# A change to a kernel

A Trainium2 kernel in raw Bass. Each change is traced through the code before it is run; then its result is given, and at the end why.

## The inputs

From the reference program:

~~~python
kernel_name = 'mk_audio_tower_d1_tok_aud1d512_r4_9e9fda'
~~~

The reference program's inputs, by name, type and shape:

~~~text
x: float32 [64, 5000]
L0_tok_weight: float32 [16, 5000, 128]
L0_tok_bias: float32 [16, 128]
L0_tok_mask: float32 [5000, 128]
L0_ffn_gate_w: float32 [8, 128]
L0_ffn_gate_b: float32 [8]
L0_ffn_sw1: float32 [2, 512, 128]
L0_ffn_sb1: float32 [2, 512]
L0_ffn_sw2: float32 [2, 128, 512]
L0_ffn_sb2: float32 [2, 128]
L0_ffn_rw1: float32 [8, 512, 128]
L0_ffn_rb1: float32 [8, 512]
L0_ffn_rw2: float32 [8, 128, 512]
L0_ffn_rb2: float32 [8, 128]
~~~

## The kernel

This version passes the check below. Lines that stand in the diff are not repeated here, as marked.

~~~python
import concourse.bass as bass
from concourse import mybir
from contextlib import ExitStack
F32 = mybir.dt.float32
F32R = mybir.dt.float32r
ALU = mybir.AluOpType
ACT = mybir.ActivationFunctionType
AX = mybir.AxisListType
# ... lines 9 to 17 stand in the diff
TOK = B * E
TILES = TOK // P
HALF = TOK // 2
NS, NR = 2, 8
NX = NS + NR
FF = 512
FB = FF // P
WX = FF + FB * P
# ... lines 26 to 32 stand in the diff
            return ctx.enter_context(nc.sbuf_tensor(name, shape, dt))
        def sem(name):
# ... lines 35 to 46 stand in the diff
        h_rows = sb("h_rows", [P, TILES, P])
        h_cols = sb("h_cols", [P, B, E])
        h_tok = sb("h_tok", [P, TILES, P])
        hn = sb("hn", [P, TILES, P])
        xn = sb("xn", [P, TILES, P])
        xn_cols = sb("xn_cols", [P, TILES, P])
        sq = sb("sq", [P, TILES, P])
        ex = sb("ex", [P, TILES, P])
        attn = sb("attn", [P, TILES, P])
        h2 = sb("h2", [P, TILES, P])
        t_tok = h_rows
        t_cols = sb("t_cols", [P, TOK])
        t_hi = sb("t_hi", [P, TOK], F32R)
        t_lo = sb("t_lo", [P, TOK], F32R)
# ... lines 61 to 68 stand in the diff
        g_sum = sb("g_sum", [P, 2, TILES])
        cmp_ge = sb("cmp_ge", [P, TILES, NR * NR])
        cmp_gt = sb("cmp_gt", [P, TILES, NR * NR])
        rank = sb("rank", [P, 3, TILES, NR])
        cw = sb("cw", [P, TILES, NR])
        cw_cols = sb("cw_cols", [NR, TOK])
        one_rows = sb("one_rows", [NS, TOK])
        cw_dram = nc.dram_tensor("cw_dram", [NX, TOK], F32, kind="Internal").ap()
        w_raw = sb("w_raw", [P, 2, WX + XB])
        bias_now = sb("bias_now", [P, 2, XB])
        w_hi = sb("w_hi", [P, 2, WX], F32R)
        w_lo = sb("w_lo", [P, 2, WX], F32R)
        over = ring[:, :, :].rearrange("p r c -> p (r c)")
        act = over[:, 0:2 * FB * HALF].rearrange("p (s c) -> p s c", s=2)
        act_hi = sb("act_hi", [P, 2, FB * HALF], F32R)
        act_lo = sb("act_lo", [P, 2, FB * HALF], F32R)
        cwb = over[:, 2 * FB * HALF:2 * FB * HALF + 2 * TOK].rearrange("p (s c) -> p s c", s=2)
        part = sb("part", [P, 2, HALF])
        acc = sb("acc", [P, TOK])
# ... lines 88 to 102 stand in the diff
        htok_copied = sem("htok_copied")
        dve_link = sem("dve_link")
        base_ready = sem("base_ready")
# ... lines 106 to 112 stand in the diff
        sq_done = sem("sq_done")
        ex_done = sem("ex_done")
# ... lines 115 to 121 stand in the diff
        logits_done = sem("logits_done")
        g_shifted = sem("g_shifted")
        g_exped = sem("g_exped")
        cw_ready = sem("cw_ready")
        cwT_done = sem("cwT_done")
        cw_copied = sem("cw_copied")
        cw_stored = sem("cw_stored")
        w_loaded = [sem("w_loaded0"), sem("w_loaded1")]
        w_rounded = sem("w_rounded")
        w_split = sem("w_split")
# ... lines 132 to 138 stand in the diff
        acc_done = sem("acc_done")
        yT_done = sem("yT_done")
        y_ready = sem("y_ready")
        out_stored = sem("out_stored")
        block = ctx.enter_context(nc.Block())
        def after(eng, s, value):
            if not isinstance(value, int) or value > 0:
                eng.wait_ge(s, value)
        def turns(eng, body):
            body(0)
            with eng.Fori(1, NX // 2 - 1) as i:
                body(i)
            body(NX // 2 - 1)
        @block.sync
        def _(eng):
            eng.dma_start(rest_tile[:, :], rest).then_inc(rest_loaded, 16)
            for r in range(RING):
                eng.dma_start(ring[:, r, :], tiles[r]).then_inc(tile_loaded[r], 16)
            with eng.Fori(1, LOOPS) as i:
                for r in range(RING):
                    eng.wait_ge(chunk_used, RING * i + (r + 1 - RING))
                    eng.dma_start(ring[:, r, :], tiles[bass.ds(RING * i + r, 1)].rearrange("a p c -> (a p) c"))\
# ... lines 161 to 174 stand in the diff
                    after(eng, part_ready, 2 * x - 2)
# ... lines 176 to 184 stand in the diff
                eng.dma_start(out.rearrange("(t p) d -> p t d", p=P)[:, 4 * q:4 * q + 4, :],
                              y[:, 4 * q:4 * q + 4, :]).then_inc(out_stored, 16)
            eng.wait_ge(out_stored, 32)
        @block.gpsimd
        def _(eng):
            eng.memset(one_rows[:, :], 1.0).then_inc(const_step, 1)
            eng.memset(ident[:, :], 0.0)
            eng.memset(block_mask[:, :], 1.0)
# ... lines 193 to 200 stand in the diff
                              base=0, pattern=[[-1, P]], channel_multiplier=1)
            bm = block_mask[:, :].rearrange("p (n e) -> p n e", e=E)
            eng.affine_select(out=bm, in_=bm, compare_op=ALU.is_ge, fill=0.0, base=0,
                              pattern=[[-E, P // E], [0, E]], channel_multiplier=1).then_inc(const_step, 1)
            eng.affine_select(out=lower[:, :, :], in_=lower[:, :, :], compare_op=ALU.is_gt, fill=0.0, base=0,
                              pattern=[[1, NR], [-1, NR]], channel_multiplier=0)
# ... lines 207 to 270 stand in the diff
            eng.wait_ge(g_shifted, 1)
            eng.activation(g_ex[:, :, :], g_sh[:, :, :], ACT.Exp).then_inc(g_exped, 1)
            def gelu(i, j):
                k = 4 * i + j
                after(eng, act_split, 2 * k - 2)
# ... lines 276 to 287 stand in the diff
                               .then_inc(cw_copied, 1)
            turns(eng, turn)
        @block.vector
        def _(eng):
            links = [0]
            def link(ins):
                links[0] += 1
# ... lines 295 to 302 stand in the diff
            with eng.Fori(0, LOOPS) as i:
                for r in range(RING):
                    eng.wait_ge(tile_loaded[r], 16 * i + 16)
                    apply_mask(ring[:, r, :], P, 0, E).then_inc(masked, 1)
            for r in range(TAIL):
                eng.wait_ge(tile_loaded[r], 16 * LOOPS + 16)
                if r < TAIL - 1:
# ... lines 310 to 321 stand in the diff
                                banks[3][:, :].rearrange("p (h l b) -> p l b h", h=4, l=2)[:, el])\
                   .then_inc(hT_copied[1], 1)
            def norm_stats(n, src, ready):
                for t in range(TILES):
                    if t % 4 == 0:
                        eng.wait_ge(ready, t // 4 + 1)
                    s = eng.bn_stats(stats[:, n, t, :], src(t))
                link(s)
                for t in range(TILES):
                    s = eng.bn_aggr(mv[:, n, t, :], stats[:, n, t, :])
                link(s)
            norm_stats(0, lambda t: h_tok[:, t, :], htok_copied)
# ... lines 334 to 346 stand in the diff
                m = block_mask[:, :].rearrange("p (o d) -> p o d", o=1).to_broadcast([P, 4, P])
                eng.tensor_tensor(attn[:, 4 * q:4 * q + 4, :], ex[:, 4 * q:4 * q + 4, :], m, ALU.mult)\
                   .then_inc(attn_ready, 1)
            for q in range(2):
                eng.wait_ge(ctx_done, q + 1)
                link(eng.reciprocal(g_sum[:, 0, 4 * q:4 * q + 4], banks[4 + q][:, 0:4]))
                for t in range(4 * q, 4 * q + 4):
                    s = eng.scalar_tensor_tensor(out=h2[:, t, :], in0=banks[2 + q][:, (t % 4) * P:(t % 4 + 1) * P],
                                                 scalar=g_sum[:, 0, t:t + 1], in1=h_tok[:, t, :],
                                                 op0=ALU.mult, op1=ALU.add)
                s.then_inc(h2_ready, 1)
# ... lines 358 to 366 stand in the diff
                link(eng.tensor_copy(t_hi[:, cols], t_cols[:, cols]))
# ... lines 368 to 374 stand in the diff
            def router():
                eng.wait_ge(g_exped, 1)
                other = g_ex[:, :, :].rearrange("p t (o e) -> p t o e", o=1).to_broadcast([P, TILES, NR, NR])
                own = g_ex[:, :, :].rearrange("p t (e o) -> p t e o", o=1).to_broadcast([P, TILES, NR, NR])
                four = lambda a: a.rearrange("p t (e f) -> p t e f", f=NR)
                eng.tensor_tensor(four(cmp_gt[:, :, :]), other, own, ALU.is_gt)
                link(eng.tensor_tensor(four(cmp_ge[:, :, :]), other, own, ALU.is_ge))
                link(eng.tensor_tensor(cmp_ge[:, :, :], cmp_ge[:, :, :], cmp_gt[:, :, :], ALU.subtract))
                low = lower[:, :, :].rearrange("p e (o f) -> p o (e f)", o=1).to_broadcast([P, TILES, NR * NR])
                link(eng.tensor_tensor(cmp_ge[:, :, :], cmp_ge[:, :, :], low, ALU.mult))
                link(eng.tensor_tensor(cmp_ge[:, :, :], cmp_ge[:, :, :], cmp_gt[:, :, :], ALU.add))
                eng.tensor_reduce(g_sum[:, 0, :], g_ex[:, :, :], AX.X, ALU.add)
                link(eng.tensor_reduce(rank[:, 0, :, :], four(cmp_ge[:, :, :]), AX.X, ALU.add))
                eng.reciprocal(g_sum[:, 1, :], g_sum[:, 0, :])
                link(eng.tensor_scalar(rank[:, 1, :, :], rank[:, 0, :, :], 2.0, None, ALU.is_lt))
                link(eng.tensor_tensor(rank[:, 2, :, :], rank[:, 1, :, :], g_ex[:, :, :], ALU.mult))
                eng.tensor_tensor(cw[:, :, :], rank[:, 2, :, :], per_tile(g_sum[:, 1, :]), ALU.mult)\
# ... lines 392 to 403 stand in the diff
                k = 4 * i + j
                s = j // 2
                eng.wait_ge(down_done, k + 1)
                eng.wait_ge(cwb_loaded[s], 16 * i + 16)
                after(eng, acc_done, k - 1)
                eng.scalar_tensor_tensor(out=part[:, j % 2, :], in0=banks[4 + j % 2][:, :],
                                         scalar=bias_now[:, s, FB:XB],
# ... lines 411 to 419 stand in the diff
                        split_act(i + 1, 0)
                    weigh(i, j)
            turns(eng, turn)
            for q in range(2):
                eng.wait_ge(yT_done, q + 1)
                eng.tensor_tensor(y[:, 4 * q:4 * q + 4, :], banks[6 + q][:, :].rearrange("p (t d) -> p t d", d=P),
                                  h2[:, 4 * q:4 * q + 4, :], ALU.add).then_inc(y_ready, 1)
        @block.tensor
# ... lines 428 to 435 stand in the diff
            for q in range(2):
                chunk(rest_tile, REST, q, True, False)
            with eng.Fori(0, LOOPS) as i:
                for r in range(RING):
                    eng.wait_ge(masked, RING * i + (r + 1))
                    for q in range(2):
                        mm = chunk(ring[:, r, :], P, q, False, False)
                    mm.then_inc(chunk_used, 1)
            for r in range(TAIL):
                for q in range(2):
                    last = r == TAIL - 1
                    eng.wait_ge(masked, RING * LOOPS + r + 1 + (q if last else 0))
                    mm = chunk(ring[:, r, :], P, q, False, last)
                    if last:
                        mm.then_inc(h_summed, 1)
            def transposes(dst, src, q, done):
                for n in range(4):
                    mm = eng.transpose(dst[:, n * P:(n + 1) * P], src(4 * q + n), ident[:, :])
# ... lines 454 to 467 stand in the diff
                for n in range(4):
                    t = 4 * q + n
# ... lines 470 to 476 stand in the diff
                    t = 4 * q + n
                    eng.matmul(banks[2 + q][:, n * P:(n + 1) * P], attn[:, t, :], hn[:, t, :], start=True, stop=True)
# ... lines 479 to 500 stand in the diff
                    after(eng, gelu_done, FB * k + (fb + 1 - FB))
                    wh, wl = (w[:, s, fb * P:(fb + 1) * P] for w in (w_hi, w_lo))
                    eng.matmul(banks[fb][:, :], wh, t_hi[:, cols], start=True, stop=False)
                    eng.matmul(banks[fb][:, :], wh, t_lo[:, cols], start=False, stop=False)
                    eng.matmul(banks[fb][:, :], wl, t_hi[:, cols], start=False, stop=True).then_inc(up_done, 1)
# ... lines 506 to 511 stand in the diff
                        eng.wait_ge(act_split, 2 * k + (fb // 2 + 1))
                    cols = slice(fb * HALF, (fb + 1) * HALF)
                    wh, wl = (w[:, s, FF + fb * P:FF + (fb + 1) * P] for w in (w_hi, w_lo))
                    o = banks[4 + j % 2][:, :]
                    eng.matmul(o, wh, act_hi[:, j % 2, cols], start=(fb == 0), stop=False)
                    eng.matmul(o, wh, act_lo[:, j % 2, cols], start=False, stop=False)
                    mm = eng.matmul(o, wl, act_hi[:, j % 2, cols], start=False, stop=(fb == FB - 1))
                mm.then_inc(down_done, 1)
            up(0, 0)
            def turn(i):
                for j in range(4):
                    if j < 3:
# ... lines 524 to 530 stand in the diff
                                               ident[:, :])
                            if t % 4 == 3:
                                mm.then_inc(cwT_done, 1)
                    down(i, j)
            turns(eng, turn)
            eng.wait_ge(cw_copied, 2)
            for q in range(2):
                eng.wait_ge(acc_done, 2 * NX - 1 + q)
                transposes(banks[6 + q], lambda t: acc[:, t * P:(t + 1) * P], q, yT_done)
def kernel(x, L0_tok_weight, L0_tok_bias, L0_tok_mask, L0_ffn_gate_w, L0_ffn_gate_b, L0_ffn_sw1, L0_ffn_sb1,
           L0_ffn_sw2, L0_ffn_sb2, L0_ffn_rw1, L0_ffn_rb1, L0_ffn_rw2, L0_ffn_rb2):
    import numpy as np
    import concourse.bacc as bacc
    from concourse.bass_utils import run_bass_kernel_spmd
# ... lines 545 to 552 stand in the diff
    b2 = np.concatenate([np.asarray(L0_ffn_sb2), np.asarray(L0_ffn_rb2)])
# ... lines 554 to 561 stand in the diff
        "gate_b": c(np.asarray(L0_ffn_gate_b).reshape(1, NR)),
    }
    nc = bacc.Bacc("TRN2", target_bir_lowering=False, num_devices=1)
    args = [nc.dram_tensor(f"{n}_dram", a.shape, F32, kind="ExternalInput").ap() for n, a in arrays.items()]
    args.append(nc.dram_tensor("out_dram", (TOK, P), F32, kind="ExternalOutput").ap())
    build(nc, *args)
    r = run_bass_kernel_spmd(nc, [{f"{n}_dram": a for n, a in arrays.items()}], core_ids=[0])
    return r.results[0]["out_dram"].reshape(B, E, P)
~~~

## The check

Each version is built for the chip and then run in the instruction-level simulator with its race detector on. The run must end, and the outputs must be finite and agree with the reference within bounds. A version can fail by a data race, a semaphore race, a deadlock, NaN or inf, wrong values, a read of memory that it has not written, or a refusal by the build. The simulator fills memory that was never written with NaN and refuses most reads of bytes that still belong to an earlier tile. The race detector takes semaphore waits and drains, with what follows from them, as order. Queue order serves between TensorE's matmuls and transposes, except in the row-tile case below; on another engine it does not order a compute instruction's write after an earlier compute instruction's read, whatever the distance. It also counts as data races, when nothing orders them, two engines on one PSUM bank and 32-partition quadrant, reads included; two matmuls from different row tiles of one tiling mode into one bank and quadrant; and two Pool instructions in which different Q7 cores both read or both write the same 16 partitions, the cores being counted from each operand's start partition. A wait on an engine's compute instruction covers its earlier compute instructions. Most reads of SBUF or PSUM bytes last written under another tensor's name are refused, padding included.

## Change 1, to the kernel above

~~~diff
--- before.py
+++ after.py
@@ -9,9 +9,10 @@
 P = 128
 B, E, G = 64, 16, 5000
 CHUNKS = G // P
-REST = G - CHUNKS * P
+REST = G - CHUNKS * P + 1
 WCOLS = E * P
-TCOLS = WCOLS + P + B
+W0 = P + B
+TCOLS = W0 + WCOLS
 RING = 6
 LOOPS = CHUNKS // RING
 TAIL = CHUNKS - LOOPS * RING
@@ -26,7 +27,7 @@
 XB = FB + 1
 LN_EPS = 1e-05
 NORM_EPS = 1e-12
-def build(nc, tiles, rest, tok_bias, experts, gate_w, gate_b, out):
+def build(nc, tiles, rest, experts, gate_w, gate_b, out):
     ctx = ExitStack()
     with ctx:
         def sb(name, shape, dt=F32):
@@ -35,12 +36,10 @@
             return ctx.enter_context(nc.semaphore(name))
         ring = sb("ring", [P, RING, TCOLS])
         rest_tile = sb("rest_tile", [REST, TCOLS])
-        bias_rows = sb("bias_rows", [P, TILES, P])
         ident = sb("ident", [P, P])
         block_mask = sb("block_mask", [P, P])
         lower = sb("lower", [P, NR, NR])
         ones = sb("ones", [P, P])
-        half_power = sb("half_power", [P, 2, TILES])
         gate_w_sb = sb("gate_w_sb", [P, NR])
         gate_b_sb = sb("gate_b_sb", [1, NR])
         zeros = sb("zeros", [P, XB])
@@ -61,8 +60,8 @@
         stats = sb("stats", [P, 2, TILES, 6])
         mv = sb("mv", [P, 2, TILES, 2])
         base = sb("base", [P, 3, TILES])
-        root = sb("root", [P, 3, TILES])
-        small = sb("small", [P, 4, TILES])
+        root = sb("root", [P, 4, TILES])
+        small = sb("small", [P, 6, TILES])
         g_max = sb("g_max", [P, TILES])
         g_sh = sb("g_sh", [P, TILES, NR])
         g_ex = sb("g_ex", [P, TILES, NR])
@@ -88,15 +87,15 @@
         y = sb("y", [P, TILES, P])
         banks = [ctx.enter_context(nc.psum_tensor(f"bank{n}", [P, 512], F32)) for n in range(8)]
         tile_loaded = [sem(f"tile_loaded{r}") for r in range(RING)]
+        last_loaded = sem("last_loaded")
         rest_loaded = sem("rest_loaded")
         rest_masked = sem("rest_masked")
         masked = sem("masked")
         chunk_used = sem("chunk_used")
         h_summed = sem("h_summed")
-        bias_loaded = sem("bias_loaded")
         gate_loaded = sem("gate_loaded")
         const_step = sem("const_step")
-        h_added = sem("h_added")
+        h_evacuated = [sem("h_evacuated0"), sem("h_evacuated1")]
         hT_done = sem("hT_done")
         hT_copied = [sem("hT_copied0"), sem("hT_copied1")]
         htok_done = sem("htok_done")
@@ -106,7 +105,7 @@
         root_ready = sem("root_ready")
         scales_ready = sem("scales_ready")
         hn_ready = sem("hn_ready")
-        xn_ready = sem("xn_ready")
+        xn_ready = [sem("xn_ready0"), sem("xn_ready1")]
         xnT_done = sem("xnT_done")
         xnT_copied = sem("xnT_copied")
         gram_done = sem("gram_done")
@@ -115,7 +114,7 @@
         attn_ready = sem("attn_ready")
         ctx_done = sem("ctx_done")
         h2_ready = sem("h2_ready")
-        t_ready = sem("t_ready")
+        t_ready = [sem("t_ready0"), sem("t_ready1")]
         tT_done = sem("tT_done")
         t_copied = sem("t_copied")
         t_split = sem("t_split")
@@ -132,7 +131,7 @@
         cwb_loaded = [sem("cwb_loaded0"), sem("cwb_loaded1")]
         up_done = sem("up_done")
         gelu_done = sem("gelu_done")
-        act_rounded = sem("act_rounded")
+        act_rounded = [sem("act_rounded0"), sem("act_rounded1")]
         act_split = sem("act_split")
         down_done = sem("down_done")
         part_ready = sem("part_ready")
@@ -161,14 +160,17 @@
                        .then_inc(tile_loaded[r], 16)
             for r in range(TAIL):
                 eng.wait_ge(chunk_used, RING * (LOOPS - 1) + r + 1)
-                eng.dma_start(ring[:, r, :], tiles[RING * LOOPS + r]).then_inc(tile_loaded[r], 16)
+                if r < TAIL - 1:
+                    eng.dma_start(ring[:, r, :], tiles[RING * LOOPS + r]).then_inc(tile_loaded[r], 16)
+                else:
+                    cut = W0 + WCOLS // 2
+                    eng.dma_start(ring[:, r, 0:cut], tiles[CHUNKS - 1, :, 0:cut]).then_inc(tile_loaded[r], 16)
+                    eng.dma_start(ring[:, r, cut:], tiles[CHUNKS - 1, :, cut:]).then_inc(last_loaded, 16)
             for x in range(2):
                 eng.dma_start(w_raw[:, x, :], experts[x]).then_inc(w_loaded[x], 16)
             eng.wait_ge(const_step, 1)
             eng.dma_start(cw_dram[0:NS, :], one_rows[:, :]).then_inc(cw_stored, 16)
-            eng.wait_ge(cw_copied, 2)
-            eng.dma_start(cw_dram[NS:NX, :], cw_cols[:, :]).then_inc(cw_stored, 16)
-            eng.wait_ge(cw_stored, 32)
+            eng.wait_ge(cw_stored, 16)
             def turn(i):
                 for s in range(2):
                     x = 2 * i + s
@@ -176,9 +178,13 @@
                     eng.dma_start(cwb[:, s, :], cw_dram[bass.ds(x, 1), :].to_broadcast([P, TOK]))\
                        .then_inc(cwb_loaded[s], 16)
                     if not isinstance(i, int) or i < NX // 2 - 1:
-                        eng.wait_ge(w_split, x + 1)
+                        eng.wait_ge(w_split, 2 * x + 2)
                         eng.dma_start(w_raw[:, s, :], experts[bass.ds(x + 2, 1)].rearrange("a p c -> (a p) c"))\
                            .then_inc(w_loaded[s], 16)
+                if isinstance(i, int) and i == 0:
+                    eng.wait_ge(cw_copied, 2)
+                    eng.dma_start(cw_dram[NS:NX, :], cw_cols[:, :]).then_inc(cw_stored, 16)
+                    eng.wait_ge(cw_stored, 32)
             turns(eng, turn)
             for q in range(2):
                 eng.wait_ge(y_ready, q + 1)
@@ -193,8 +199,6 @@
             eng.memset(lower[:, :, :], 1.0)
             eng.memset(ones[:, :], 1.0)
             eng.memset(zeros[:, :], 0.0)
-            eng.memset(half_power[:, 0, :], -0.5)
-            eng.memset(half_power[:, 1, :], 0.5)
             eng.memset(acc[:, :], 0.0).then_inc(const_step, 1)
             eng.wait_ge(const_step, 2)
             eng.affine_select(out=ident[:, :], in_=ident[:, :], compare_op=ALU.not_equal, fill=1.0,
@@ -207,64 +211,83 @@
             eng.wait_ge(const_step, 3)
             eng.affine_select(out=bm, in_=bm, compare_op=ALU.is_ge, fill=0.0, base=E - 1,
                               pattern=[[E, P // E], [0, E]], channel_multiplier=-1).then_inc(const_step, 1)
-            def split_weights(s, x):
-                eng.wait_ge(w_loaded[s], 8 * (x - s) + 16 if isinstance(x, int) else 8 * x + (16 - 8 * s))
-                after(eng, down_done, 2 * x - 2)
-                eng.tensor_tensor(bias_now[:, s, :], w_raw[:, s, WX:], zeros[:, :], ALU.add)
-                eng.tensor_copy(w_hi[:, s, :], w_raw[:, s, 0:WX]).then_inc(w_rounded, 1)
-                eng.wait_ge(w_rounded, x + 1)
-                eng.tensor_tensor(w_lo[:, s, :], w_raw[:, s, 0:WX], w_hi[:, s, :].bitcast(F32), ALU.subtract)\
+            def low_parts(part, s, x):
+                eng.wait_ge(w_rounded, 2 * x + (part + 1))
+                b, cols = (slice(0, FB), slice(FB, XB))[part], slice(part * FF, (part + 1) * FF)
+                eng.tensor_tensor(bias_now[:, s, b], w_raw[:, s, WX + b.start:WX + b.stop], zeros[:, b], ALU.add)
+                eng.tensor_tensor(w_lo[:, s, cols], w_raw[:, s, cols], w_hi[:, s, cols].bitcast(F32), ALU.subtract)\
                    .then_inc(w_split, 1)
             for x in range(2):
-                split_weights(x, x)
-            eng.wait_ge(base_ready, 1)
-            eng.tensor_tensor(root[:, 0, :], base[:, 0, :], half_power[:, 0, :], ALU.pow)
-            eng.tensor_tensor(root[:, 1, :], base[:, 1, :], half_power[:, 1, :], ALU.pow).then_inc(root_ready, 1)
-            eng.wait_ge(root_ready, 1)
-            eng.wait_ge(htok_copied, 2)
-            for t in range(TILES):
-                eng.tensor_scalar(hn[:, t, :], h_tok[:, t, :], mv[:, 0, t, 0:1], root[:, 0, t:t + 1],
-                                  ALU.subtract, ALU.mult).then_inc(hn_ready, 1)
-            eng.wait_ge(base_ready, 2)
-            eng.tensor_tensor(root[:, 2, :], base[:, 2, :], half_power[:, 0, :], ALU.pow).then_inc(root_ready, 1)
+                for m in range(2):
+                    low_parts(m, x, x)
             def turn(i):
+                more = not isinstance(i, int) or i < NX // 2 - 1
                 for j in range(4):
                     k = 4 * i + j
+                    if j % 2 == 0 and more:
+                        eng.wait_ge(gelu_done, FB * (k + 2))
+                        low_parts(0, j // 2, 2 * i + (j // 2 + 2))
                     eng.wait_ge(part_ready, k + 1)
                     after(eng, acc_done, k - 1)
                     half = acc[:, (j % 2) * HALF:(j % 2 + 1) * HALF]
                     eng.tensor_tensor(half, half, part[:, j % 2, :], ALU.add).then_inc(acc_done, 1)
-                    if j % 2 and (not isinstance(i, int) or i < NX // 2 - 1):
-                        split_weights(j // 2, 2 * i + (j // 2 + 2))
+                    if j % 2 and more:
+                        low_parts(1, j // 2, 2 * i + (j // 2 + 2))
             turns(eng, turn)
         @block.scalar
         def _(eng):
-            for el in range(2):
-                eng.dma_start(bias_rows[el * B:(el + 1) * B, :, :],
-                              tok_bias[el:el + 1].to_broadcast([B, TILES * P]).rearrange("p (t d) -> p t d", d=P))\
-                   .then_inc(bias_loaded, 16)
             eng.dma_start(gate_w_sb[:, :], gate_w).then_inc(gate_loaded, 16)
             eng.dma_start(gate_b_sb[:, :], gate_b).then_inc(gate_loaded, 16)
+            eng.wait_ge(const_step, 2)
+            eng.activation(root[:, 3, 0:1], ones[:, 0:1], ACT.Sqrt)
+            tiled = lambda a: a.rearrange("p (t d) -> p t d", d=P)
+            eng.wait_ge(h_summed, 2)
+            eng.activation(h_rows[:, 4:8, :], tiled(banks[1][:, :]), ACT.Copy).then_inc(h_evacuated[1], 1)
             eng.wait_ge(hT_done, 1)
             for el in range(2):
-                a = eng.activation(h_cols[:, :, el * 8:el * 8 + 4],
-                                   banks[2][:, :].rearrange("p (h l b) -> p l b h", h=4, l=2)[:, el],
-                                   ACT.Copy)
-                a.then_inc(hT_copied[0], 1)
+                eng.activation(h_cols[:, :, el * 8:el * 8 + 4],
+                               banks[2][:, :].rearrange("p (h l b) -> p l b h", h=4, l=2)[:, el],
+                               ACT.Copy).then_inc(hT_copied[0], 1)
             for q in range(2):
                 eng.wait_ge(htok_done, q + 1)
-                eng.activation(h_tok[:, 4 * q:4 * q + 4, :], banks[4 + q][:, :].rearrange("p (t d) -> p t d", d=P),
-                               ACT.Copy).then_inc(htok_copied, 1)
+                eng.activation(h_tok[:, 4 * q:4 * q + 4, :], tiled(banks[4 + q][:, :]), ACT.Copy)\
+                   .then_inc(htok_copied, 1)
+            eng.wait_ge(base_ready, 1)
+            eng.activation(root[:, 0:2, :], base[:, 0:2, :], ACT.Sqrt).then_inc(root_ready, 1)
+            eng.wait_ge(scales_ready, 1)
+            for t in range(4, 8):
+                n = eng.activation(xn[:, t, :], h_tok[:, t, :], ACT.Identity, scale=small[:, 2, t:t + 1],
+                                   bias=small[:, 3, t:t + 1])
+            n.then_inc(xn_ready[1], 1)
             for q in range(2):
                 eng.wait_ge(xnT_done, q + 1)
-                eng.activation(xn_cols[:, 4 * q:4 * q + 4, :], banks[6 + q][:, :].rearrange("p (t d) -> p t d", d=P),
-                               ACT.Copy).then_inc(xnT_copied, 1)
+                eng.activation(xn_cols[:, 4 * q:4 * q + 4, :], tiled(banks[6 + q][:, :]), ACT.Copy)\
+                   .then_inc(xnT_copied, 1)
             for q in range(2):
                 eng.wait_ge(gram_done, q + 1)
-                eng.activation(sq[:, 4 * q:4 * q + 4, :], banks[q][:, :].rearrange("p (t d) -> p t d", d=P),
-                               ACT.Square).then_inc(sq_done, 1)
+                eng.activation(sq[:, 4 * q:4 * q + 4, :], tiled(banks[q][:, :]), ACT.Square).then_inc(sq_done, 1)
                 eng.wait_ge(sq_done, q + 1)
                 eng.activation(ex[:, 4 * q:4 * q + 4, :], sq[:, 4 * q:4 * q + 4, :], ACT.Exp).then_inc(ex_done, 1)
+            def high_parts(part, s, x):
+                cols = slice(part * FF, (part + 1) * FF)
+                if part == 0:
+                    eng.wait_ge(w_loaded[s], 8 * (x - s) + 16 if isinstance(x, int) else 8 * x + (16 - 8 * s))
+                    after(eng, gelu_done, 2 * FB * (x - 1))
+                else:
+                    after(eng, down_done, 2 * (x - 1))
+                eng.activation(w_hi[:, s, cols], w_raw[:, s, cols], ACT.Copy).then_inc(w_rounded, 1)
+            eng.activation(root[:, 3, 1:2], ones[:, 0:1], ACT.Sqrt)
+            for x in range(2):
+                for m in range(2):
+                    high_parts(m, x, x)
+            eng.wait_ge(base_ready, 2)
+            eng.activation(root[:, 2, :], base[:, 2, :], ACT.Sqrt).then_inc(root_ready, 1)
+            eng.activation(root[:, 3, 2:3], ones[:, 0:1], ACT.Exp)
+            eng.wait_ge(scales_ready, 2)
+            for t in range(4, 8):
+                n = eng.activation(t_tok[:, t, :], h2[:, t, :], ACT.Identity, scale=small[:, 4, t:t + 1],
+                                   bias=small[:, 5, t:t + 1])
+            n.then_inc(t_ready[1], 1)
             for q in range(2):
                 eng.wait_ge(tT_done, q + 1)
                 eng.activation(t_cols[:, q * HALF:(q + 1) * HALF], banks[6 + q][:, :], ACT.Copy).then_inc(t_copied, 1)
@@ -276,12 +299,23 @@
                 for fb in range(FB):
                     eng.wait_ge(up_done, FB * k + (fb + 1))
                     eng.activation(act[:, j % 2, fb * HALF:(fb + 1) * HALF], banks[fb][:, :], ACT.Gelu,
-                                   bias=bias_now[:, j // 2, fb:fb + 1])\
-                       .then_inc(gelu_done, 1)
+                                   bias=bias_now[:, j // 2, fb:fb + 1]).then_inc(gelu_done, 1)
+                after(eng, down_done, k - 1)
+                eng.wait_ge(gelu_done, FB * k + FB)
+                eng.activation(act_hi[:, j % 2, 2 * HALF:], act[:, j % 2, 2 * HALF:], ACT.Copy)\
+                   .then_inc(act_rounded[1], 1)
             def turn(i):
+                first = isinstance(i, int) and i == 0
+                last = isinstance(i, int) and i == NX // 2 - 1
                 for j in range(4):
                     gelu(i, j)
-                    if isinstance(i, int) and i == 0 and j == 0:
+                    if j % 2 and not last:
+                        high_parts(0, j // 2, 2 * i + (j // 2 + 2))
+                    if j == 2 and not last:
+                        high_parts(1, 0, 2 * i + 2)
+                    if j == 0 and not first:
+                        high_parts(1, 1, 2 * i + 1)
+                    if first and j == 2:
                         for q in range(2):
                             eng.wait_ge(cwT_done, q + 1)
                             eng.activation(cw_cols[:, q * HALF:(q + 1) * HALF], banks[6 + q][0:NR, :], ACT.Copy)\
@@ -295,8 +329,8 @@
                 ins.then_inc(dve_link, 1)
                 eng.wait_ge(dve_link, links[0])
             def apply_mask(tile, parts, e0, e1):
-                w = tile[:, e0 * P:e1 * P].rearrange("p (e d) -> p e d", d=P)
-                m = tile[:, WCOLS:WCOLS + P].rearrange("p (o d) -> p o d", o=1).to_broadcast([parts, e1 - e0, P])
+                w = tile[:, W0 + e0 * P:W0 + e1 * P].rearrange("p (e d) -> p e d", d=P)
+                m = tile[:, 0:P].rearrange("p (o d) -> p o d", o=1).to_broadcast([parts, e1 - e0, P])
                 return eng.tensor_tensor(w, w, m, ALU.mult)
             eng.wait_ge(rest_loaded, 16)
             apply_mask(rest_tile, REST, 0, E).then_inc(rest_masked, 1)
@@ -310,12 +344,12 @@
                     apply_mask(ring[:, r, :], P, 0, E).then_inc(masked, 1)
                 else:
                     for q in range(2):
+                        if q:
+                            eng.wait_ge(last_loaded, 16)
                         apply_mask(ring[:, r, :], P, 8 * q, 8 * q + 8).then_inc(masked, 1)
-            eng.wait_ge(bias_loaded, 32)
-            for q in range(2):
-                eng.wait_ge(h_summed, q + 1)
-                eng.tensor_tensor(h_rows[:, 4 * q:4 * q + 4, :], banks[q][:, :].rearrange("p (t d) -> p t d", d=P),
-                                  bias_rows[:, 4 * q:4 * q + 4, :], ALU.add).then_inc(h_added, 1)
+            eng.wait_ge(h_summed, 1)
+            eng.tensor_copy(h_rows[:, 0:4, :], banks[0][:, :].rearrange("p (t d) -> p t d", d=P))\
+               .then_inc(h_evacuated[0], 1)
             eng.wait_ge(hT_done, 2)
             for el in range(2):
                 eng.tensor_copy(h_cols[:, :, el * 8 + 4:el * 8 + 8],
@@ -334,13 +368,20 @@
             eng.tensor_scalar(base[:, 0, :], mv[:, 0, :, 1], LN_EPS, None, ALU.add)
             eng.tensor_scalar(base[:, 1, :], mv[:, 0, :, 1], float(P), None, ALU.mult).then_inc(base_ready, 1)
             eng.wait_ge(root_ready, 1)
-            link(eng.tensor_tensor(small[:, 0, :], root[:, 0, :], root[:, 1, :], ALU.mult))
-            link(eng.tensor_scalar(small[:, 1, :], small[:, 0, :], NORM_EPS, None, ALU.add))
-            link(eng.reciprocal(small[:, 2, :], small[:, 1, :]))
-            link(eng.tensor_tensor(small[:, 3, :], small[:, 2, :], root[:, 0, :], ALU.mult))
+            link(eng.scalar_tensor_tensor(out=small[:, 0, :], in0=root[:, 0, :], scalar=NORM_EPS, in1=root[:, 1, :],
+                                          op0=ALU.mult, op1=ALU.add))
+            link(eng.reciprocal(small[:, 2, :], small[:, 0, :]))
+            eng.scalar_tensor_tensor(out=small[:, 3, :], in0=mv[:, 0, :, 0], scalar=-1.0, in1=small[:, 2, :],
+                                     op0=ALU.mult, op1=ALU.mult).then_inc(scales_ready, 1)
+            for t in range(4):
+                s = eng.tensor_scalar(xn[:, t, :], h_tok[:, t, :], mv[:, 0, t, 0:1], small[:, 2, t:t + 1],
+                                      ALU.subtract, ALU.mult)
+            s.then_inc(xn_ready[0], 1)
+            link(eng.reciprocal(small[:, 1, :], root[:, 0, :]))
             for t in range(TILES):
-                eng.tensor_scalar(xn[:, t, :], h_tok[:, t, :], mv[:, 0, t, 0:1], small[:, 3, t:t + 1],
-                                  ALU.subtract, ALU.mult).then_inc(xn_ready, 1)
+                s = eng.tensor_scalar(hn[:, t, :], h_tok[:, t, :], mv[:, 0, t, 0:1], small[:, 1, t:t + 1],
+                                      ALU.subtract, ALU.mult)
+            s.then_inc(hn_ready, 1)
             eng.wait_ge(const_step, 4)
             for q in range(2):
                 eng.wait_ge(ex_done, q + 1)
@@ -358,9 +399,13 @@
             norm_stats(1, lambda t: h2[:, t, :], h2_ready)
             eng.tensor_scalar(base[:, 2, :], mv[:, 1, :, 1], LN_EPS, None, ALU.add).then_inc(base_ready, 1)
             eng.wait_ge(root_ready, 2)
-            for t in range(TILES):
-                eng.tensor_scalar(t_tok[:, t, :], h2[:, t, :], mv[:, 1, t, 0:1], root[:, 2, t:t + 1],
-                                  ALU.subtract, ALU.mult).then_inc(t_ready, 1)
+            link(eng.reciprocal(small[:, 4, :], root[:, 2, :]))
+            eng.scalar_tensor_tensor(out=small[:, 5, :], in0=mv[:, 1, :, 0], scalar=-1.0, in1=small[:, 4, :],
+                                     op0=ALU.mult, op1=ALU.mult).then_inc(scales_ready, 1)
+            for t in range(4):
+                s = eng.tensor_scalar(t_tok[:, t, :], h2[:, t, :], mv[:, 1, t, 0:1], small[:, 4, t:t + 1],
+                                      ALU.subtract, ALU.mult)
+            s.then_inc(t_ready[0], 1)
             for q in range(2):
                 cols = slice(q * HALF, (q + 1) * HALF)
                 eng.wait_ge(t_copied, q + 1)
@@ -368,7 +413,7 @@
                 eng.tensor_tensor(t_lo[:, cols], t_cols[:, cols], t_hi[:, cols].bitcast(F32), ALU.subtract)\
                    .then_inc(t_split, 1)
             eng.wait_ge(logits_done, 1)
-            logits = banks[5][:, 0:TILES * NR].rearrange("p (t e) -> p t e", e=NR)
+            logits = banks[6][:, 0:TILES * NR].rearrange("p (t e) -> p t e", e=NR)
             link(eng.tensor_reduce(g_max[:, :], logits, AX.X, ALU.max))
             per_tile = lambda a: a.rearrange("p (t o) -> p t o", o=1).to_broadcast([P, TILES, NR])
             eng.tensor_tensor(g_sh[:, :, :], logits, per_tile(g_max[:, :]), ALU.subtract).then_inc(g_shifted, 1)
@@ -392,12 +437,12 @@
                    .then_inc(cw_ready, 1)
             def split_act(i, j):
                 k = 4 * i + j
-                for pair in range(2):
-                    cols = slice(pair * 2 * HALF, (pair + 1) * 2 * HALF)
-                    eng.wait_ge(gelu_done, FB * k + (2 * pair + 2))
-                    after(eng, down_done, k - 1)
-                    eng.tensor_copy(act_hi[:, j % 2, cols], act[:, j % 2, cols]).then_inc(act_rounded, 1)
-                    eng.wait_ge(act_rounded, 2 * k + (pair + 1))
+                eng.wait_ge(gelu_done, FB * k + 2)
+                after(eng, down_done, k - 1)
+                first, second = slice(0, 2 * HALF), slice(2 * HALF, 4 * HALF)
+                eng.tensor_copy(act_hi[:, j % 2, first], act[:, j % 2, first]).then_inc(act_rounded[0], 1)
+                for rounded, cols in zip(act_rounded, (first, second)):
+                    eng.wait_ge(rounded, k + 1)
                     eng.tensor_tensor(act_lo[:, j % 2, cols], act[:, j % 2, cols],
                                       act_hi[:, j % 2, cols].bitcast(F32), ALU.subtract).then_inc(act_split, 1)
             def weigh(i, j):
@@ -411,9 +456,10 @@
                                          in1=cwb[:, s, (j % 2) * HALF:(j % 2 + 1) * HALF],
                                          op0=ALU.add, op1=ALU.mult).then_inc(part_ready, 1)
             split_act(0, 0)
-            router()
             def turn(i):
                 for j in range(4):
+                    if isinstance(i, int) and i == 0 and j == 1:
+                        router()
                     if j < 3:
                         split_act(i, j + 1)
                     elif not isinstance(i, int) or i < NX // 2 - 1:
@@ -428,8 +474,8 @@
         def _(eng):
             def chunk(tile, parts, q, start, stop):
                 for el in range(2):
-                    c = (2 * q + el) * 512
-                    mm = eng.matmul(banks[q][el * B:(el + 1) * B, :], tile[0:parts, WCOLS + P:TCOLS],
+                    c = W0 + (2 * q + el) * 512
+                    mm = eng.matmul(banks[q][el * B:(el + 1) * B, :], tile[0:parts, P:W0],
                                     tile[0:parts, c:c + 512], start=start, stop=stop)
                 return mm
             eng.wait_ge(rest_masked, 1)
@@ -454,14 +500,14 @@
                 mm.then_inc(done, 1)
             eng.wait_ge(const_step, 4)
             for q in range(2):
-                eng.wait_ge(h_added, q + 1)
+                eng.wait_ge(h_evacuated[q], 1)
                 transposes(banks[2 + q], lambda t: h_rows[:, t, :], q, hT_done)
             eng.wait_ge(hT_copied[0], 2)
             eng.wait_ge(hT_copied[1], 2)
             for q in range(2):
                 transposes(banks[4 + q], lambda t: h_cols[:, 8 * t:8 * t + 8, :], q, htok_done)
             for q in range(2):
-                eng.wait_ge(xn_ready, 4 * q + 4)
+                eng.wait_ge(xn_ready[q], 1)
                 transposes(banks[6 + q], lambda t: xn[:, t, :], q, xnT_done)
             for q in range(2):
                 eng.wait_ge(xnT_copied, q + 1)
@@ -470,7 +516,7 @@
                     mm = eng.matmul(banks[q][:, n * P:(n + 1) * P], xn_cols[:, t, :], xn_cols[:, t, :],
                                     start=True, stop=True)
                 mm.then_inc(gram_done, 1)
-            eng.wait_ge(hn_ready, TILES)
+            eng.wait_ge(hn_ready, 1)
             for q in range(2):
                 eng.wait_ge(attn_ready, q + 1)
                 for n in range(4):
@@ -479,22 +525,22 @@
                     mm = eng.matmul(banks[4 + q][:, n:n + 1], attn[:, t, :], ones[:, 0:1], start=True, stop=True)
                 mm.then_inc(ctx_done, 1)
             for q in range(2):
-                eng.wait_ge(t_ready, 4 * q + 4)
+                eng.wait_ge(t_ready[q], 1)
                 transposes(banks[6 + q], lambda t: t_tok[:, t, :], q, tT_done)
             eng.wait_ge(gate_loaded, 32)
             for t in range(TILES):
                 if t % 4 == 0:
                     eng.wait_ge(t_copied, t // 4 + 1)
-                eng.matmul(banks[5][:, t * NR:(t + 1) * NR], t_cols[:, t * P:(t + 1) * P], gate_w_sb[:, :],
+                eng.matmul(banks[6][:, t * NR:(t + 1) * NR], t_cols[:, t * P:(t + 1) * P], gate_w_sb[:, :],
                            start=True, stop=False)
-                mm = eng.matmul(banks[5][:, t * NR:(t + 1) * NR], ones[0:1, :], gate_b_sb[:, :],
+                mm = eng.matmul(banks[6][:, t * NR:(t + 1) * NR], ones[0:1, :], gate_b_sb[:, :],
                                 start=False, stop=True)
             mm.then_inc(logits_done, 1)
             def up(i, j):
                 k = 4 * i + j
                 s, cols = (j // 2) % 2, slice((j % 2) * HALF, (j % 2 + 1) * HALF)
                 if j % 2 == 0:
-                    eng.wait_ge(w_split, 2 * i + (j // 2 + 1))
+                    eng.wait_ge(w_split, 4 * i + (j + 1))
                 if isinstance(k, int) and k < 2:
                     eng.wait_ge(t_split, k + 1)
                 for fb in range(FB):
@@ -506,6 +552,8 @@
             def down(i, j):
                 k = 4 * i + j
                 s = j // 2
+                if j % 2 == 0:
+                    eng.wait_ge(w_split, 4 * i + (j + 2))
                 after(eng, part_ready, k - 1)
                 for fb in range(FB):
                     if fb % 2 == 0:
@@ -524,7 +572,7 @@
                         up(i, j + 1)
                     elif not isinstance(i, int) or i < NX // 2 - 1:
                         up(i + 1, 0)
-                    if isinstance(i, int) and i == 0 and j == 0:
+                    if isinstance(i, int) and i == 0 and j == 2:
                         eng.wait_ge(cw_ready, 1)
                         for t in range(TILES):
                             mm = eng.transpose(banks[6 + t // 4][0:NR, (t % 4) * P:(t % 4 + 1) * P], cw[:, t, :],
@@ -545,8 +593,10 @@
     c = np.ascontiguousarray
     weight = np.asarray(L0_tok_weight)
     order = [e for q in range(2) for el in range(2) for e in range(8 * el + 4 * q, 8 * el + 4 * q + 4)]
-    rows = np.concatenate([weight[order].transpose(1, 0, 2).reshape(G, WCOLS), np.asarray(L0_tok_mask),
-                           np.asarray(x).T], axis=1)
+    rows = np.concatenate([np.asarray(L0_tok_mask), np.asarray(x).T,
+                           weight[order].transpose(1, 0, 2).reshape(G, WCOLS)], axis=1)
+    bias_row = np.concatenate([np.ones((1, W0), np.float32),
+                               np.asarray(L0_tok_bias)[order].reshape(1, WCOLS)], axis=1)
     w1 = np.concatenate([np.asarray(L0_ffn_sw1), np.asarray(L0_ffn_rw1)])
     w2 = np.concatenate([np.asarray(L0_ffn_sw2), np.asarray(L0_ffn_rw2)])
     b1 = np.concatenate([np.asarray(L0_ffn_sb1), np.asarray(L0_ffn_rb1)])
@@ -554,8 +604,7 @@
     w2t = w2.transpose(0, 2, 1).reshape(NX, FB, P, P).transpose(0, 2, 1, 3).reshape(NX, P, FB * P)
     arrays = {
         "tiles": c(rows[:CHUNKS * P].reshape(CHUNKS, P, TCOLS)),
-        "rest": c(rows[CHUNKS * P:]),
-        "tok_bias": c(np.asarray(L0_tok_bias).reshape(2, E // 2 * P)),
+        "rest": c(np.concatenate([rows[CHUNKS * P:], bias_row])),
         "experts": c(np.concatenate([w1.transpose(0, 2, 1), w2t, b1.reshape(NX, FB, P).transpose(0, 2, 1),
                                      b2[:, :, None]], axis=2)),
         "gate_w": c(np.asarray(L0_ffn_gate_w).T),
~~~

### Trace

1. Hunks in diff order.
 - Constants: REST 8 → 9 (G = 5000, 39 × 128 = 4992), W0 = 128 + 64 = 192, TCOLS = 192 + 2048 = 2240. A tile row becomes mask, x, weights.
 - `bias_rows`, `half_power` and argument `tok_bias` go; `root` and `small` grow.
 - Semaphores: `last_loaded`, and pairs `h_evacuated`, `xn_ready`, `t_ready`, `act_rounded`.
 - Sync: last tile loaded in two DMAs; `cw_stored` wait is 16 before the turns; the `cw_copied` wait and second store move to the end of turn 0; `w_split` thresholds double.
 - Pool: `low_parts` replaces `split_weights`; pow and normalising work go.
 - ACT: bias DMAs go; square roots, half of `xn` and `t_tok`, `high_parts`, and half of `act_hi` arrive.
 - DVE: mask offsets, bank 0 evacuation, new scale arithmetic, half splits, router moved into turn 0.
 - PE: column offsets, logits in bank 6, separate `w_split` waits in `up` and `down`, cw transposes at j == 2.
 - Host: new column order, bias row appended to `rest`.

2. Bias through the matmul. The ninth row of `rest` has ones for mask and x, and `L0_tok_bias[order]` for weights. Mask leaves the bias; the ones in columns P:W0 are the stationary operand, so each of the 64 outputs gets bias once. `chunk` picks `c = W0 + (2 * q + el) * 512`, and `order` lists q, then el, then 8·el + 4·q + n, which is where `h_rows[el*64+b, 4q+n]` got its bias before. Values agree.

3. Last tile. Is the second half masked before it lands? cut = 192 + 1024 = 1216. DVE waits `tile_loaded[2]` at 16·6 + 16 = 112 for mask, x and weights 0–7, then `eng.wait_ge(last_loaded, 16)` for the rest. Closed.

4. Scales. ACT writes `root[:, 0:2]` = sqrt(var + eps), sqrt(P·var), then `root_ready`. DVE forms root0·(eps') + root1, takes the reciprocal, and -mean times it. The former scale was r/(r·root1 + eps), r = 1/root0, which equals 1/(root1 + eps·root0). Same value. ACT uses Identity with scale `small[:, 2]` and bias `small[:, 3]`, after `scales_ready` 1. The reciprocal is linked before `small[:, 3]` is computed. `hn` uses the reciprocal of root0, linked. Correct.

5. Weight counters. ACT emits w_rounded as x0p0, x0p1, x1p0, x1p1, then in turn i: (0, x = 2i+2) at j = 1, (1, 2i+2) at j = 2, (0, 2i+3) at j = 3, and (1, 2i+3) at the next turn's j = 0. Pool waits `2 * x + (part + 1)` in the same order. Only ACT increments `w_rounded`, only Pool `w_split`. For i = 1, j = 2 `up` waits 4 + 3 = 7, i.e. x = 3 part 0; `down` waits 8. Both match.

6. Can the split cycle? Pool at turn 0, j = 1 waits for x2p1, which ACT does after gelu(0,2) and `down_done` 2. PE runs up(0,2), down(0,1) with x0 and x1 already split. In the middle, Pool at turn i−1, j = 3 waits for ACT at turn i, j = 0, after gelu(i,0); up(i,0) needs x = 2i part 0, made by Pool at turn i−1, j = 0. No cycle. Overwrites: `gelu_done` FB·(k+2) covers both ups of the old expert, and `part_ready` at j = 1 or 3 covers its downs and bias reads.

7. Activation halves. ACT waits its own `gelu_done` FB·k + 4 and `down_done` k − 1 before writing the second half of `act_hi`; DVE waits both `act_rounded` counts at k + 1. Each semaphore has one incrementing engine. Closed.

8. Logits in bank 6. The tT transpose in bank 6 is read by ACT; PE waits `t_copied` 1 before t = 0. DVE's reads come before `cw_ready`, which PE awaits before the cw transposes rewrite bank 6. Closed. Down(0,1) in bank 5 no longer meets the logits, which permits the router's later place.

9. The sync queue at the end of the tile loads. Facts: `over` is the whole ring flattened, and `cwb = over[:, 2 * FB * HALF:...]` starts at 2·4·512 = 4096 and holds two slots of 1024. Ring slot 1 is columns 2240–4479, slot 2 is 4480–6719. So `cwb[:, 0, :]`, columns 4096–5119, is ring slot 1 columns 1856–2239 (weights) and ring slot 2 columns 0–639 (mask, x and weights). TAIL = 39 − 36 = 3, so the final tiles sit in slots 0, 1, 2.

10. Question: what orders the first `cwb` DMA after the use of those final tiles? The removed lines were
 `eng.wait_ge(cw_copied, 2)` before the turns; `cw_copied` followed logits, router and transposes, hence every ring read. Now the sync stream is: wait `chunk_used` 31, 32, 33 and issue the tail loads; issue two w_raw loads; `eng.wait_ge(const_step, 1)`; store `one_rows`; `eng.wait_ge(cw_stored, 16)`; then turn(0).
 In turn(0), s = 0, x = 0: `after(eng, part_ready, 2 * x - 2)` has value −2, and `after` emits a wait only for a positive integer. Next is the DMA into `cwb[:, 0, :]`.

11. Test of each remaining wait. `chunk_used` 33 says that the previous content of slot 2 (chunk 32) was used, not chunks 37 and 38. `const_step` 1 is Pool's memset of `one_rows`; Pool waits on nothing from the ring. `cw_stored` 16 is the store of that constant into `cw_dram`. None of them covers `tile_loaded[1]`, `tile_loaded[2]`, `masked` or `h_summed`. The sync engine does not wait on the tail loads' semaphores at all.
 The Trainium skill's DMA page says that two DMAs are not ordered by sharing a queue or engine; only the completion semaphore orders them. So the `cwb` write and the tail loads into the same bytes are unordered, as are the DVE mask accesses on slots 1 and 2 and the PE reads of them in `chunk(ring[:, r, :], ...)`.

12. Does slot 1 escape? For s = 1, the DMA follows `eng.wait_ge(w_split, 2)`, which needs ACT's `high_parts`, after `gram_done` and so after all ring reads. Slot 1 of `cwb` is ordered. The `act` overlay is also safe, since ACT's gelu follows `h_summed` 2 and the later chain. Only the first slot's transfer is exposed.

13. The move of the dynamic cw store itself: rows 2–9 are stored at the end of turn 0 and awaited at 32 before x = 2 is read. That is sound; rows 0 and 1 are stored earlier, so turn 0 reads written DRAM.

14. Weighing. The fault of steps 10–11 is in the printed lines and holds on every schedule, since no semaphore path exists from the tail tiles' load, mask or matmuls to the first `cwb` DMA. The store of ones may even finish while the last tile is being consumed, so weights or mask could be overwritten and values go wrong too, but the unordered accesses come first. No deadlock or semaphore race was found elsewhere. The forecast is a data race on the ring bytes under `cwb[:, 0, :]`.

Verdict before the run: it fails with a data race (chance of passing: 4 in 100).

### Result

The version failed with a data race.

~~~text
RaceCondition: Single-core race (core 0)
WRITE(ring) without proper synchronization with prior op READ(ring) which is PE instruction #156, but this WRITE is only synchronized with PE instructions through #136. The current op is SDMA packets on HWDGE queue of SP (qSPDynamicHW) engines 0,1,2,3,4,5,6,7,8,9,10,11,12,13,14,15 (#44 on engine 0).
Prior Instruction I-1060 :  PE Matmult out=[dt.float32@bank1_set+32768:[[512, 64], [1, 512]]] in=[dt.float32@ring_set+3968:[[13440, 128], [1, 512]], dt.float32@ring_set+2368:[[13440, 128], [1, 64]]] start_tensor_calc=False stop_tensor_calc=False tile_size=(128, 64) tile_position=(0, 64) 
Current Instruction I-136 :  SP DMACopy wait:S[cw_stored]>=16 out=[dt.float32@ring_set+4096:[[13440, 128], [1, 1024]]] in=[dt.float32@cw_dram_set:[[0, 128], [1, 1024]]] queue=qSPDynamicHW mode=Copy oob_is_err=True cce_op=AluOpType.bypass single_packet=False ant_dge_precooked=True  update:S[cwb_loaded0]+=16
~~~

## Trying a fix

Steps 10 and 11 found it. The SP write at `ring` column 4096 is `cwb[:, 0, :]`; PE #156 still reads slot 1 from 3968, while SP is ordered only through PE #136. Repair: SP must await `h_summed` 2, PE's last ring read, before the turns.

~~~diff
--- before.py
+++ after.py
@@ -172,4 +172,5 @@
             eng.dma_start(cw_dram[0:NS, :], one_rows[:, :]).then_inc(cw_stored, 16)
             eng.wait_ge(cw_stored, 16)
+            eng.wait_ge(h_summed, 2)
             def turn(i):
                 for s in range(2):
~~~

The second `h_summed` increment follows every PE ring read, and PE's `masked` waits bring in the DVE accesses and, through them, the tail loads. All those loads are issued before the new wait, so no cycle arises. PE alone increments the semaphore and never passes 2. The cw store stays in turn 0. The remaining risk is a second fault among the many moved counters, hidden by this early race; a recount of the printed ones shows none. Chance of passing: 91 in 100.

The patched version passed the check.

The pass confirms the missing order: PE's second `h_summed` increment lies on the matmul that reads x columns of ring slot 2, bytes under `cwb[:, 0, :]`, so nothing weaker than that point would do. The patch cures the fault. It gives up only the unsafe early start; the deferred store stays in turn 0. The line could equally stand directly before the first `cwb` DMA. The patched version was not run on a chip.

## Why change 1 failed

The deciding rule is that a DMA into bytes that a compute engine reads earlier, when another engine issues it, needs a semaphore path from that read. It is shown by the code and the message. Before the change, the early `eng.wait_ge(cw_copied, 2)` gave that path. A chip would be exposed too: the engines are synchronised only by semaphores, and the Trainium skill's DMA page says that a shared queue does not make an earlier DMA's write finish before a later DMA's write. Damage on a chip was not run.

The trace in hindsight. Steps 9 to 11 decided it, with the right cause. Their column ranges, `chunk_used` 33 and the value -2 hold on a recount. Two side remarks are false, and neither touches the verdict. Step 8 ends by saying that moving the logits off bank 5 permits the router's later place: `router` reads `g_ex` in SBUF, and DVE's reads of the logits bank stand before `split_act(0, 0)`, so the `act_split` wait in `down(0, 1)` orders them with either bank. Step 10 says that `after` emits a wait only for a positive integer: it also emits one for a loop value that is not a Python int, though in turn 0 the value is an integer. Step 12's claim that only the first `cwb` slot is exposed agrees with the code. The patched version's pass, with one added wait, supports the checks of bias, counters, bank 6 and the moved store in steps 2 to 8 and 13 under the simulator, apart from that remark in step 8.

To carry over. When a wait is moved later so that a DMA can start earlier, check every buffer the DMA writes for another view of the same bytes, and find the remaining semaphore path from the last reads and writes through that view.
